# A change to a kernel

A Trainium2 kernel in raw Bass. Each change is traced through the code before it is run; then its result is given, and at the end why.

## The inputs

From the reference program:

~~~python
kernel_name = 'mk_macaron_d4_jaxref_r8_44bd70'
~~~

The reference program's inputs, by name, type and shape:

~~~text
L0_attn_x: float32 [4, 1024, 128]
L0_attn_w_qkv: float32 [384, 128]
L0_attn_b_qkv: float32 [384]
L0_attn_w_out: float32 [128, 128]
L0_attn_b_out: float32 [128]
L0_ffn_w1_w: float32 [512, 128]
L0_ffn_w1_s: float32 [512]
L0_ffn_w2_w: float32 [512, 128]
L0_ffn_w2_s: float32 [512]
L0_ffn_h1_w: float32 [512, 512]
L0_ffn_h1_s: float32 [512]
L0_ffn_h2_w: float32 [512, 512]
L0_ffn_h2_s: float32 [512]
L0_ffn_w3_w: float32 [128, 512]
L0_ffn_w3_s: float32 [128]
L1_attn_in_proj_w: float32 [512, 128]
L1_attn_conv_w: float32 [256, 1, 4]
L1_attn_conv_b: float32 [256]
L1_attn_x_proj_w: float32 [32, 256]
L1_attn_dt_proj_w: float32 [256, 256]
L1_attn_dt_proj_b: float32 [256]
L1_attn_out_proj_w: float32 [128, 256]
L1_attn_A_log: float32 [16]
L1_attn_D_param: float32 [256]
L1_ffn_gate_w: float32 [8, 128]
L1_ffn_gate_b: float32 [8]
L1_ffn_w1: float32 [8, 128, 128]
L1_ffn_b1: float32 [8, 128]
L1_ffn_w2: float32 [8, 128, 128]
L1_ffn_b2: float32 [8, 128]
L1_ffn_w3: float32 [8, 128, 128]
L1_ffn_b3: float32 [8, 128]
L2_attn_in_proj_w: float32 [256, 128]
L2_attn_conv_w: float32 [128, 2]
L2_attn_conv_b: float32 [128]
L2_attn_x_proj_w: float32 [96, 128]
L2_attn_dt_proj_w: float32 [128, 64]
L2_attn_dt_proj_b: float32 [128]
L2_attn_A_log: float32 [128, 16]
L2_attn_Dp: float32 [128]
L2_attn_out_proj_w: float32 [128, 128]
L2_attn_mnorm_g: float32 [128]
L2_attn_mnorm_b: float32 [128]
L2_attn_n1_g: float32 [128]
L2_attn_n1_b: float32 [128]
L2_attn_n2_g: float32 [128]
L2_attn_n2_b: float32 [128]
L2_attn_n3_g: float32 [128]
L2_attn_n3_b: float32 [128]
L2_attn_ffn_w1: float32 [512, 128]
L2_attn_ffn_w2: float32 [128, 512]
L2_attn_fe_w: float32 [128, 128]
L2_attn_fe_b: float32 [128]
L2_ffn_router_w: float32 [128, 8]
L2_ffn_w1: float32 [8, 128, 128]
L2_ffn_w2: float32 [8, 128, 128]
L2_ffn_shared_gate_up: float32 [128, 256]
L2_ffn_shared_down: float32 [128, 128]
L2_ffn_shared_gate_w: float32 [128, 1]
L3_attn_Wq: float32 [128, 128]
L3_attn_Wk: float32 [128, 128]
L3_attn_Wv: float32 [128, 128]
L3_attn_Wp: float32 [128, 128]
L3_attn_bp: float32 [128]
L3_attn_conv_w: float32 [128, 3]
L3_attn_conv_b: float32 [128]
L3_ffn_Wr: float32 [8, 128]
L3_ffn_br: float32 [8]
L3_ffn_W1: float32 [8, 512, 128]
L3_ffn_b1: float32 [8, 512]
L3_ffn_W2: float32 [8, 128, 512]
L3_ffn_b2: float32 [8, 128]
L3_ffn_gamma: float32 [128]
L3_ffn_beta: float32 [128]
~~~

## The kernel

This version passes the check below. Parts that the changes do not touch are left out, as marked.

~~~python
import concourse.bass as bass
from concourse import mybir
from collections import namedtuple
P = 128
T = 4096
NB, S = 4, 1024
C = 512
NC_ = T // C
TILE = 128
TPC = C // TILE
NH, HD = 16, 8
E8 = 8
# ... lines 13 to 18 left out
AX = mybir.AxisListType
# ... lines 20 to 25 left out
N0 = {"q": 0, "qs": 128, "k": 256, "ks": 384, "v": 512, "o": 640}
# ... lines 27 to 48 left out
MATS = {"ident": 0, "heads": 128, "num": 256, "den": 480, "centre": 704, "mask_st": 832, "mask_ts": 960, "pick": 1088}
KEPT_MATS = 704
# ... lines 51 to 54 left out
norm_in norm_stat norm_mean norm_veps norm_pow norm_flat norm_back norm_out norm_lo
wl_in0 wl_in1 wl_hi wl_lo
# ... lines 57 to 63 stand in the diff
native_in bias_mm bias_sum bias_turn bias_out gk_in0 gk_in1
m1_z1 m1_h1 m1_lo1 m1_z2 m1_wt m1_z3 m1_done
# ... lines 66 to 73 left out
Norm = namedtuple("Norm", "at key src ready pair dst free gain bias pace", defaults=(1.0,))
# ... lines 75 to 77 left out
        at = next(part, None)
# ... lines 79 to 82 left out
        at = next(first[2], None)
# ... lines 84 to 88 left out
    out, before = {}, {}
    for i, (_, key, release) in enumerate(sorted(uses, key=lambda u: u[0])):
        place = places[i % len(places)]
        out[key] = (place, before.get(place))
        before[place] = release
        out["end", place] = release
    return out
def build(nc, x_t, w0, w1, w2, w3, n0, n1, n2, n3, rw, cols, rows, mats, rope, zero, out):
    place = [nc.sbuf_base + 63 & ~63]
    def at(name, shape, dt, offset=None):
        size = 2 if dt == BF16 else 4
        for n in shape[1:]:
            size *= n
        where = place[0] if offset is None else offset
        if offset is None:
            place[0] = where + (size + 63 & ~63)
        return nc.alloc_sbuf_tensor_at(name, shape, dt, offset=where)
# ... lines 106 to 110 left out
    X = at("x_res", [P, T], F32)
    colv = at("feature_cols", [P, NCOLS], F32)
    rowv = at("row_consts", [P, NROWS], F32)
    matf = at("const_mats", [P, KEPT_MATS], F32)
# ... lines 115 to 131 left out
    w0n = at("attn0_weights", [P, N0_COLS], F32)
    xn_t = at("normed", [P, 3, C], F32)
    xp_t = at("normed_pairs", [P, 2, 2, C], F32R)
    flat = at("norm_flat", [P, 2, C], F32)
    gr_t = at("gate_scratch", [P, 2, C], F32)
    wlt = at("weight_staging", [P, 2, C], F32)
    main_at = take(22 * SLOT)
    main = at("main_tiles", [P, 22, C], F32, main_at)
# ... lines 140 to 142 left out
    rope_t = at("rope", [P, 2, S], F32, wa + 8 * L0W_COLS)
    v_t = at("v_rows", [P, 8, 176], F32, wa + 8 * L0W_COLS + 8 * S)
# ... lines 145 to 150 stand in the diff
    wb = take(8 * (L1W_COLS + L2W_COLS))
    qs_t = at("q_stacks", [P, 3, 2, S], BF16, wb)
# ... lines 153 to 164 left out
    nat_t = at("spare_nat", [P, 7, C], F32, nat)
# ... lines 166 to 168 left out
    assert place[0] <= 229344, place[0]
    psum = nc.alloc_psum_tensor("banks", [P, 8, C], F32)
# ... lines 171 to 182 stand in the diff
    def chunk(c):
        return X[:, c * C:(c + 1) * C]
    ident = matf[:, 0:P]
    heads = matf[:, MATS["heads"]:MATS["heads"] + P]
    raw, raw_swapped = main[:, 21, :], main[:, 20, :]
    def add_mask(eng, o, side, mask):
        for half in range(2):
            m = (matb if half == side else matb_swapped)[64 * side:64 * side + 64, :]
            c0, c1 = (64 * half, TILE) if mask == 1 else (0, 64 * half + 64)
            z = eng.matmul(o[:, c0:c1], m[:, 0:P], m[:, mask * P + c0:mask * P + c1], start=False, stop=half == 1,
                           tile_position=(64 * side, 0))
        return z
# ... lines 195 to 198 left out
        eng.matmul(o, wh, hi, start=first, stop=False)
        eng.matmul(o, wl, hi, start=False, stop=False)
        return eng.matmul(o, wh, lo, start=False, stop=last)
    on_pe, on_act, on_dve, on_pool, on_sp = [], [], [], [], []
    x_ready = [lambda c=c: (x_in[c], 16) for c in range(NC_)]
    norms, xn_uses = [], []
# ... lines 205 to 207 left out
    def normed(key):
        return s.norm_out, norm_no[key] + 1
# ... lines 210 to 221 left out
        for half in range(2):
# ... lines 223 to 236 left out
        for kind, ne in (("l1", 8), ("l2", 9), ("l3", 8)):
# ... lines 238 to 245 left out
        for kind, ne in (("l1", 8), ("l2", 9), ("l3", 8)):
# ... lines 247 to 269 left out
        out, before = [], {}
# ... lines 271 to 275 left out
    def norm_dst(m):
        return xn(m.key) if m.dst is None else m.dst()
    def pe_norm_in(eng):
        for n, (m, (b, free)) in enumerate(zip(norms, norm_banks())):
            yield m.at
            if free:
# ... lines 282 to 287 stand in the diff
                sl = slice(t * TILE, (t + 1) * TILE)
                z = eng.transpose(psum[:, b, sl], src[:, sl], ident)
            z.then_inc(s.norm_in)
    def dve_norm_stats(eng):
        for n, (m, (b, _)) in enumerate(zip(norms, norm_banks())):
# ... lines 293 to 313 left out
        for n, (m, (b, _)) in enumerate(zip(norms, norm_banks())):
# ... lines 315 to 325 left out
        for n, (m, (b, _)) in enumerate(zip(norms, norm_banks())):
# ... lines 327 to 332 left out
    def act_norm_out(eng):
        for n, (m, (b, _)) in enumerate(zip(norms, norm_banks())):
# ... lines 335 to 340 left out
            if not m.pair or m.dst is not None or m.key in xn_at:
                free = xn_at[m.key][1] if m.dst is None else m.free
# ... lines 343 to 350 left out
        for n, (m, (b, _)) in enumerate(zip(norms, norm_banks())):
# ... lines 352 to 375 left out
    def sp_stage(eng):
        for k, (when, before, dst, src) in enumerate(staged):
            yield when
            if k >= 2:
                eng.wait_ge(s.wl_lo, k - 1)
# ... lines 381 to 383 left out
    def dve_stage(eng):
        for k, (when, before, dst, src) in enumerate(staged):
# ... lines 386 to 392 left out
            eng.tensor_tensor(dst[:, 1, :], tile, hi.bitcast(F32), ALU.subtract).then_inc(s.wl_lo)
    on_sp.append(sp_stage)
    on_dve.append(dve_stage)
    FFN_US = 31.0
    T_FFN = 42.0
    w0_count = stage_weights(3.0, 2.4, lambda: (), in_pieces(w0r, w0, L0W_COLS))
# ... lines 399 to 405 stand in the diff
        plan_ffn(i)
    def w0_parts(name, i):
        return parts(w0r, L0W[name] + i * P)
    def ffn_gate_at(i, f):
        if i % NC_ == 0:
            return ffn_b[i] - 12.0 + 3.0 * f
# ... lines 412 to 423 left out
    def pe_ffn_gated(eng):
        for i in range(len(ffn_b)):
            for f in range(4):
                q = 4 * i + f
                yield ffn_gate_at(i, f)
                if f == 0:
                    eng.wait_ge(*paired(("ffn", i)))
                if i == 0 and f == 0:
# ... lines 432 to 437 stand in the diff
                split_mm(eng, psum[:, 4, :], w0_parts("w1", f), hi, lo, True, True).then_inc(s.ffn_up)
                if q >= 1:
                    eng.wait_ge(s.ffn_g, q)
                split_mm(eng, psum[:, 5, :], w0_parts("w2", f), hi, lo, True, True).then_inc(s.ffn_gt)
    def act_ffn_tanh(eng):
        for i in range(len(ffn_b)):
            for f in range(4):
# ... lines 445 to 447 left out
                if q >= 2:
                    eng.wait_ge(s.ffn_glo, q - 1)
                eng.activation(gate_tile(q), psum[:, 4, :], ACT.Tanh, scale=tanh_cols[:, f:f + 1]).then_inc(s.ffn_tanh)
    def dve_ffn_gated(eng):
        for i in range(len(ffn_b)):
            for f in range(4):
# ... lines 454 to 457 left out
                eng.scalar_tensor_tensor(out=h, in0=h, scalar=1.0, in1=psum[:, 4, :], op0=ALU.add,
                                         op1=ALU.mult).then_inc(s.ffn_mid)
# ... lines 460 to 482 left out
    def pe_ffn_hidden(eng):
        for i, begin in enumerate(ffn_b):
            for o in range(8):
# ... lines 486 to 491 left out
                elif o == 4:
                    eng.wait_ge(s.ffn_lo, 8 * i + 4)
                    if i == 0:
                        eng.wait_ge(s.wl_lo, 10)
                if j >= 2:
                    eng.wait_ge(s.ffn_h, j - 1)
                if o == 4 and i % NC_:
                    eng.wait_ge(s.ffn_done, i)
                if j == 64:
                    eng.wait_ge(s.at_exp, AT_EXPS)
                if j == 65:
                    eng.wait_ge(s.at_acc, AT_ACCS)
# ... lines 504 to 507 left out
                z.then_inc(s.ffn_z)
    def act_ffn_hidden(eng):
        for i, begin in enumerate(ffn_b):
            for o in range(8):
                j = 8 * i + o
                yield begin + FFN_H[o] + 3.0
                eng.wait_ge(s.ffn_z, j + 1)
# ... lines 515 to 521 stand in the diff
                eng.activation(hid_tile(j), psum[:, 6 + o % 2, :], ACT.Gelu, scale=scale).then_inc(s.ffn_h)
    def dve_ffn_lo(eng):
        for i, begin in enumerate(ffn_b):
            for o in range(8):
                j = 8 * i + o
                yield begin + FFN_H[o] + 4.6
                hi, lo = pair_b(o) if o < 4 else pair_c(o - 4)
                eng.wait_ge(s.ffn_h, j + 1)
                eng.tensor_tensor(lo, hid_tile(j), hi.bitcast(F32), ALU.subtract).then_inc(s.ffn_lo)
    def ffn_last_at(i):
        return ffn_b[i + 1] + 10.4 if i % NC_ < NC_ - 1 else ffn_b[i] + FFN_US
    def pe_ffn_last(eng):
        for i in range(len(ffn_b)):
            yield ffn_last_at(i)
            eng.wait_ge(s.ffn_lo, 8 * i + 8)
            if i == 0:
                eng.wait_ge(s.wl_lo, w0_count)
# ... lines 539 to 543 left out
            z.then_inc(s.ffn_w3)
    def dve_ffn_last(eng):
        for i in range(len(ffn_b)):
            yield ffn_last_at(i) + 3.0
            xs = chunk(i % NC_)
            eng.wait_ge(s.ffn_w3, i + 1)
            eng.scalar_tensor_tensor(out=xs, in0=psum[:, 6, :], scalar=s3half[:, :], in1=xs, op0=ALU.mult,
                                     op1=ALU.add).then_inc(s.ffn_done)
    on_pe += [pe_ffn_gated, pe_ffn_hidden, pe_ffn_last]
    on_act += [act_ffn_tanh, act_ffn_ghi, act_ffn_hidden]
    on_dve += [dve_ffn_gated, dve_ffn_glo, dve_ffn_lo, dve_ffn_last]
    Q_PART = (0, 0, 1, 0, 2, 1)
# ... lines 556 to 606 stand in the diff
    def rest_of(g):
        at_ = 256 * (g % 2) + 32
        return gr_t[:, 0, at_:at_ + 16].rearrange("p (h i) -> p h i", h=4)
    def low_of(g):
        at_ = 256 * (g % 2) + 64
        return gr_t[0:32, 0, at_:at_ + 64].bitcast(BF16)
    def q_of(g, h, j0, j1):
        return qs_t[64 * (h % 2):64 * (h % 2) + 64, g % 3, h // 2, j0:j1]
    def k_of(g, h, j0, j1):
        return ks_t[64 * (h % 2):64 * (h % 2) + 64, g % 3, h, j0:j1]
    def turned(t, table):
        return nat_t[:, 2 * (t % 2) + table, :]
    def found(g, half):
        return main[:, 10 + 2 * g + half, :]
    def sp_attn_setup(eng):
        yield 20.0
        eng.dma_start(rope_t[:, :, :], rope).then_inc(s.at_in, 16)
        eng.dma_start(w0n[:, :], n0).then_inc(s.at_in, 16)
        eng.wait_ge(s.at_set, 1)
        for h in range(2):
            for n in range(3):
                row = 64 * h + ROWS_H
                eng.dma_start(ks_t[row:row + 1, n, h:4:2, :], fin_ones[0:2, :]).then_inc(s.at_in, 16)
    def dve_attn_setup(eng):
        yield 12.0
        eng.memset(fin_ones, 1.0)
        eng.memset(ks_t.bitcast(F32)[:, :, :, :], 0.0)
# ... lines 634 to 719 stand in the diff
                                          rowv[:, ROWS["bv"]:ROWS["bv"] + P].rearrange("p (h c) -> p h c", c=HD), ALU.add)
# ... lines 721 to 746 stand in the diff
                                         op1=ALU.add).then_inc(s.ring_free)
    def turns():
# ... lines 749 to 787 stand in the diff
            if g >= 3:
                eng.wait_ge(s.at_score, 48 * (g - 2))
            eng.wait_ge(s.part_out0, 96 * (b + 1))
            eng.wait_ge(s.part_out1, 96 * (b + 1))
            for h in range(2):
                for side, order in ((0, Q_PART), (1, K_PART)):
                    for n, part in enumerate(order):
                        at_ = 64 * h + HD * n
                        src = parts_d[b, side, part].rearrange("(j h d) t -> h d j t", h=2, d=HD)[h, :, 2 * (g % 4):2 * (g % 4) + 2]
                        dst = qs_t[at_:at_ + HD, k, :, :] if side == 0 else ks_t[at_:at_ + HD, k, h:4:2, :]
# ... lines 798 to 800 left out
                              zero.bitcast(BF16).rearrange("p (j t) -> p j t", j=2)).then_inc(stack_in[k], 16)
# ... lines 802 to 906 stand in the diff
                             [(w1r[:, :, 2 * e * P:2 * (e + 2) * P], w1[:, 3 * e * P:3 * (e + 2) * P]
                               .rearrange("p (e k) -> p e k", e=2)[:, :, 0:2 * P]) for e in range(0, E8, 2)])
    w2_count = stage_weights(group_at[GROUPS] + 54.0, 6.0, attn_over,
# ... lines 910 to 918 left out
    def pe_bias(eng):
        yield group_at[GROUPS] + 140.0
        eng.wait_ge(s.native_in, 48)
        eng.wait_ge(s.ring_free, RING_ITEMS)
# ... lines 923 to 973 left out
        at_ = 32 * GRID[k]
# ... lines 975 to 983 left out
        for n, (when, kind, key) in enumerate(gated):
# ... lines 985 to 1007 left out
        for n, (when, kind, key) in enumerate(gated):
# ... lines 1009 to 1015 left out
        for n, (when, kind, key) in enumerate(gated):
# ... lines 1017 to 1023 left out
    def dve_gates(eng):
        step, pows = 0, 0
        for n, (when, kind, key) in enumerate(gated):
# ... lines 1027 to 1030 left out
            begin = step
# ... lines 1032 to 1145 left out
        for n, (when, kind, key) in enumerate(gated):
# ... lines 1147 to 1168 left out
        for u, (when, key, e, _) in enumerate(spread):
# ... lines 1170 to 1178 left out
    def plan_moe(key, kind, c, begin, xp_release, keep=None):
        at_ = begin - 32.0
# ... lines 1181 to 1204 left out
        for cc, begin in enumerate(m1_at):
# ... lines 1206 to 1208 left out
        for cc, begin in enumerate(m1_at):
# ... lines 1210 to 1218 left out
        for k, cc, e, when in m1_items(0.0):
# ... lines 1220 to 1233 left out
        for k, cc, e, when in m1_items(1.2):
# ... lines 1235 to 1244 left out
        for k, cc, e, when in m1_items(3.0):
# ... lines 1246 to 1250 left out
        for k, cc, e, when in m1_items(5.4):
# ... lines 1252 to 1264 left out
        for k, cc, e, when in m1_items(6.8):
# ... lines 1266 to 1274 left out
        for k, cc, e, when in m1_items(9.6):
# ... lines 1276 to 1288 left out
        for cc, begin in enumerate(m1_at):
# ... lines 1290 to 1316 left out
        x_ready[c] = lambda i=i: ma_dve(i, "x")
# ... lines 1318 to 1323 left out
    MA_STEP = {name: (bank, after) for bank, uses in MA_BANKS.items() for name, after, _, _ in uses}
    ma_bank = {}
    for bank, uses in MA_BANKS.items():
# ... lines 1327 to 1329 left out
        before = ma_bank[i, name][1]
        return {2: (s.m1_h1, 64), 3: (s.m1_h1, 64), 4: (s.m1_wt, 64), 5: (s.m1_wt, 64),
                6: (s.m1_done, 8)}[MA_STEP[name][0]] if before is None else before
    def pe_ma_front(eng, chunks):
        for i in chunks:
            for name in ("in0", "in1", "gate0", "gate1"):
                bank, after = MA_STEP[name]
# ... lines 1337 to 1390 left out
    def pe_ma_back(eng, chunks):
        for i in chunks:
# ... lines 1393 to 1403 left out
            for k, x in enumerate((xc0, xc1)):
                for half in range(2):
                    w = N1["x"] + k * 32 + half * 16
                    z = eng.matmul(psum[32 * half:32 * half + 16, 6, :], w1n[:, w:w + 16], x, start=k == 0, stop=k == 1,
                                   tile_position=(0, 32 * half))
# ... lines 1409 to 1502 left out
    def m2_items(after, shared=0.0):
        for cc, begin in enumerate(m2_at):
# ... lines 1505 to 1507 left out
        for k, cc, e, when in m2_items(0.0):
# ... lines 1509 to 1535 left out
        for k, cc, e, when in m2_items(1.0):
# ... lines 1537 to 1545 left out
        for k, cc, e, when in m2_items(2.4):
# ... lines 1547 to 1558 left out
        for k, cc, e, when in m2_items(5.0, 1.0):
# ... lines 1560 to 1572 left out
        for cc, begin in enumerate(m2_at):
# ... lines 1574 to 1623 left out
        for name, after, who, step in MISC:
# ... lines 1625 to 1647 left out
        x_ready[c] = lambda i=i: mb_dve(i, "x")
    def pe_mb(eng, chunks):
        for i in chunks:
            for name, after, _, _ in MISC:
                yield mb_at[i] + after
                bank = misc_bank(i, name)
# ... lines 1654 to 1809 left out
        for q, i, n, when in state_items(0.0):
# ... lines 1811 to 1819 left out
        for q, i, n, when in state_items(-1.6):
# ... lines 1821 to 1832 left out
        for q, i, n, when in state_items(0.3):
# ... lines 1834 to 1839 left out
        for q, i, n, when in state_items(1.4):
# ... lines 1841 to 1849 left out
        for q, i, n, when in state_items(3.2):
# ... lines 1851 to 1855 left out
        for q, i, n, when in state_items(0.6):
# ... lines 1857 to 1864 left out
        for q, i, n, when in state_items(1.8):
# ... lines 1866 to 1871 left out
        for q, i, n, when in state_items(3.5):
# ... lines 1873 to 1877 left out
        for q, i, n, when in state_items(6.8):
# ... lines 1879 to 1912 left out
        for cc, begin in enumerate(m3_at):
# ... lines 1914 to 1922 left out
        for j, cc, e, f, when in m3_blocks(0.0):
# ... lines 1924 to 1939 left out
        for j, cc, e, f, when in m3_blocks(1.2):
# ... lines 1941 to 1952 left out
        for j, cc, e, f, when in m3_blocks(2.9):
# ... lines 1954 to 1958 left out
        for j, cc, e, f, when in m3_blocks(4.2):
# ... lines 1960 to 1973 left out
        for j, cc, e, f, when in m3_blocks(5.1):
# ... lines 1975 to 1983 left out
        for j, cc, e, f, when in m3_blocks(6.1):
# ... lines 1985 to 1992 left out
        for cc, begin in enumerate(m3_at):
# ... lines 1994 to 2018 left out
        for half in range(2):
# ... lines 2020 to 2162 left out
    norms.sort(key=lambda m: m.at)
# ... lines 2164 to 2208 left out
    bq, bk, bv = np.split(g["L0_attn_b_qkv"], 3)
# ... lines 2210 to 2242 left out
    num = (i % 32 < 8) & (band == 96 + 8 * (i // 32) + i % 32)
    den = (i % 32 == 8) & (band >= 96 + 8 * (i // 32)) & (band < 104 + 8 * (i // 32))
# ... lines 2245 to 2265 left out
~~~

## The check

Each version is built for the chip and then run in the instruction-level simulator with its race detector on. The run must end, and the outputs must be finite and agree with the reference within bounds. A version can fail by a data race, a semaphore race, a deadlock, NaN or inf, wrong values, a read of memory that it has not written, or a refusal by the build. The simulator fills memory that was never written with NaN and refuses most reads of bytes that still belong to an earlier tile. The race detector takes semaphore waits and drains, with what follows from them, as order. Queue order serves between TensorE's matmuls and transposes, except in the row-tile case below; on another engine it does not order a compute instruction's write after an earlier compute instruction's read, whatever the distance. It also counts as data races, when nothing orders them, two engines on one PSUM bank and 32-partition quadrant, reads included; two matmuls from different row tiles of one tiling mode into one bank and quadrant; and two Pool instructions in which different Q7 cores both read or both write the same 16 partitions, the cores being counted from each operand's start partition. A wait on an engine's compute instruction covers its earlier compute instructions. Most reads of SBUF or PSUM bytes last written under another tensor's name are refused, padding included.

## Change 1, to the kernel above

~~~diff
--- before.py
+++ after.py
@@ -57,7 +57,7 @@
 ffn_up ffn_tanh ffn_mid ffn_gt ffn_g ffn_ghi ffn_glo ffn_z ffn_h ffn_lo ffn_w3 ffn_done
 at_set at_in at_full at_hi at_rest at_mid at_parts part_out0 part_out1 stack_in0 stack_in1 stack_in2
 ring_pe ring_free at_top shift_out shift_in0 shift_in1 shift_in2
-at_score at_exp at_pv at_acc
+at_score at_exp at_pv at_acc found_out0 found_out1 den_in den_rec rec_out rec_in num_in num_rec
 nat_in ones_set neg_exp neg_ready
 gate_mm gate_step gate_pow gate_turn gate_out
 gt_in0 gt_in1 gt_in2 gt_in3 gt_in4 gt_in5
@@ -145,6 +145,7 @@
     spare_a = wa + 8 * L0W_COLS + 8 * S + 8 * 176 * 4
     was_r = at("spare_a_pair", [P, 2, C], F32R, spare_a)
     was = at("spare_a", [P, 3, C], F32, spare_a)
+    v2_t = at("v_rows_odd", [P, 8, 176], F32, spare_a)
     assert spare_a + 3 * SLOT <= wa + 65536
     wa_t = at("mamba_tiles", [P, 32, C], F32, wa)
     w3r = at("moe3_weights", [P, E8, 2, L3W_COLS], F32R, wa)
@@ -171,12 +172,15 @@
     gates_d = nc.dram_tensor("gates_d", [6 * NC_, 9 * C], F32, kind="Internal").ap()
     parts_d = nc.dram_tensor("parts_d", [NB, 2, 3, P, S], BF16, kind="Internal").ap()
     shift_d = nc.dram_tensor("shift_d", [NB, NH, 8, TILE], BF16, kind="Internal").ap()
+    found_d = nc.dram_tensor("found_d", [NB, 2, NH, 32, C], F32, kind="Internal").ap()
+    rec_d = nc.dram_tensor("rec_d", [NB, 2, NH, C], F32, kind="Internal").ap()
     s = Sems(*[nc.alloc_semaphore(name) for name in SEMS])
     x_in = [s.x_in0, s.x_in1, s.x_in2, s.x_in3, s.x_in4, s.x_in5, s.x_in6, s.x_in7]
     gt_in = [s.gt_in0, s.gt_in1, s.gt_in2, s.gt_in3, s.gt_in4, s.gt_in5]
     wl_in = [s.wl_in0, s.wl_in1]
     part_out = [s.part_out0, s.part_out1]
     stack_in = [s.stack_in0, s.stack_in1, s.stack_in2]
+    found_out = [s.found_out0, s.found_out1]
     shift_in = [s.shift_in0, s.shift_in1, s.shift_in2]
     def col(name, i=0):
         return colv[:, COLS[name] + i:COLS[name] + i + 1]
@@ -282,6 +286,8 @@
                 eng.wait_ge(*free)
             elif b:
                 eng.wait_ge(s.gate_step, GATE_STEPS["l1"])
+            if m.key == ("ffn", NC_):
+                eng.wait_ge(s.at_exp, SCORES_IN_0)
             eng.wait_ge(*m.ready())
             src = m.src()
             for t in range(TPC):
@@ -399,7 +405,7 @@
     ffn_b = [T_FFN + FFN_US * i for i in range(NC_)]
     def plan_ffn(i):
         c, key = i % NC_, ("ffn", i)
-        begin = ffn_b[i] - 40.0 if i % NC_ == 0 else ffn_b[i] - FFN_US - 16.0
+        begin = ffn_b[i] - (28.0 if i else 40.0) if i % NC_ == 0 else ffn_b[i] - FFN_US - 16.0
         norms.append(Norm(begin, key, lambda: chunk(c), x_ready[c], lambda: (s.ffn_gt, 4 * i + 4), None, None, None, None))
         x_ready[c] = lambda: (s.ffn_done, i + 1)
     for i in range(NC_):
@@ -432,6 +438,7 @@
                     eng.wait_ge(s.wl_lo, 2)
                 if q == 32:
                     eng.wait_ge(s.at_exp, AT_EXPS)
+                    eng.wait_ge(s.ring_free, RING_ODD)
                 if q >= 1:
                     eng.wait_ge(s.ffn_mid, q)
                 hi, lo = pair_of(("ffn", i))
@@ -515,7 +522,8 @@
                 if j >= 2:
                     eng.wait_ge(s.ffn_lo, j - 1)
                 if j == 64:
-                    eng.wait_ge(s.ring_free, RING_ITEMS)
+                    eng.wait_ge(s.found_out0, 64 * NB)
+                    eng.wait_ge(s.found_out1, 64 * NB)
                 hi = (pair_b(o) if o < 4 else pair_c(o - 4))[0]
                 scale = col("h1s" if o < 4 else "h2s", o % 4)
                 eng.activation(hi, psum[:, 6 + o % 2, :], ACT.Gelu, scale=scale)
@@ -556,51 +564,55 @@
     K_PART = (0, 1, 0, 2, 0, 1)
     ROWS_H = 6 * HD
     GROUPS = 4 * NB
-    GROUP_US = 31.0
+    GROUP_US = 27.0
+    SEARCH_LEAD = GROUP_US + 16.0
+    PROJ_LEAD = 2 * GROUP_US + 40.0
     T_AT = ffn_b[-1] + FFN_US + 4.0
     group_at = [T_AT + GROUP_US * g for g in range(GROUPS + 1)]
-    HEAD_US = 0.62
-    ITEM_US = 0.7
     AT_EXPS, AT_PVS, AT_ACCS = 48 * GROUPS, 12 * GROUPS, 2 * GROUPS
-    fin = gr_t[:, 1, :]
-    fin_ones = fin.bitcast(BF16)
-    for b in range(NB):
-        for half in range(2):
-            c = 2 * b + half
-            at_ = group_at[4 * b] - (108.0 if b else 126.0) + (14.0 if b else 31.0) * half
-            free = (lambda b=b, half=half: (s.ring_free, ring_no["v", b - 1, half] + 1)) if b else (lambda: (s.wl_lo, w0_count))
-            norms.append(Norm(at_, ("at", c), lambda c=c: chunk(c), x_ready[c], None, lambda half=half: wlt[:, half, :], free,
-                              None, None))
-    SEARCH = []
-    for i in range(8):
-        per, k0 = (2, 2, 1, 1)[i % 4], C * (i // 4)
-        if i >= 4:
-            SEARCH += [(i, side, side + 2 * j, 1, 0, C) for j in range(2) for side in range(2)]
-        SEARCH += [(i, side, side + 2 * j, per, k0, (i + 1) * TILE) for j in range(0, 2, per) for side in range(2)]
+    fin_ones = gr_t[:, 1, :].bitcast(BF16)
+    den_t, rec_t = gr_t[:, 1, 0:64], gr_t[:, 1, 64:128]
+    num_t, recs_t = wlt[:, 0, :], wlt[:, 1, :]
+    at_tiles = [wlt[:, 0, :], wlt[:, 1, :], xn_t[:, 0, :], xn_t[:, 1, :], xn_t[:, 2, :], nat_t[:, 4, :], nat_t[:, 5, :],
+                nat_t[:, 6, :]]
+    for c in range(NC_):
+        at_ = ffn_b[c + 1] + 27.0 if c < NC_ - 2 else ffn_b[NC_ - 1] + (17.0, 36.0)[c - NC_ + 2]
+        free = (lambda: (s.wl_lo, w0_count)) if c < 2 else None if c < 5 else \
+            (lambda: (s.ffn_glo, 4 * NC_)) if c < 7 else (lambda: (s.ffn_lo, 8 * NC_))
+        norms.append(Norm(at_, ("at", c), lambda c=c: chunk(c), x_ready[c], None, lambda c=c: at_tiles[c], free, None, None))
+    SEARCH = [(i, 0, 2, 0, (i + 1) * TILE) for i in range(2)] + \
+        [(i, j, 1, 0, (i + 1) * TILE) for i in range(2, 4) for j in range(2)]
+    SEARCH += [n for i in range(4, 8) for n in [(i, j, 1, 0, C) for j in range(2)] +
+               [(i, j, (2, 2, 1, 1)[i - 4], C, (i + 1) * TILE) for j in range(0, 2, (2, 2, 1, 1)[i - 4])]]
+    search_us = [0.0]
+    for _, _, per, k0, k1 in SEARCH:
+        search_us.append(search_us[-1] + 0.12 + 2 * per * (k1 - k0) / 960.0)
+    search_us = [GROUP_US * u / search_us[-1] for u in search_us]
+    found_at = [[group_at[g] + GROUP_US * (0.293, 1.0)[half] + 4.0 for half in range(2)] for g in range(GROUPS)]
     items = []
     for b in range(NB):
         begin = group_at[4 * b]
         for half in range(2):
             for side in range(2):
-                for table in range(2):
-                    items.append((begin - 94.0 + 14.0 * half + 4.8 * side + 2.4 * table, ("proj", b, half, side, table)))
-            items.append((begin + 1.5 + 1.2 * half, ("v", b, half)))
-            last = group_at[4 * b + 4] + 4.0 + 13.0 * half
-            items += [(last, ("den", b, half)), (last + 0.1, ("num", b, half)), (last + 9.0, ("out", b, half))]
+                items.append((begin - PROJ_LEAD + 14.0 * half + 4.8 * side, ("proj", b, half, side)))
+            items.append((begin - 16.0 + 2.0 * half, ("v", b, half)))
+            items.append((found_at[4 * b + 3][half] + 19.0, ("out", b, half)))
     for g in range(GROUPS):
-        begin = group_at[g] - 45.0
-        items += [(begin + ITEM_US * n, ("search", g, n)) for n in range(len(SEARCH))]
-        items.append((begin + ITEM_US * len(SEARCH) + 2.0, ("turn", g)))
+        begin = group_at[g] - SEARCH_LEAD
+        items += [(begin + search_us[n], ("search", g, n)) for n in range(len(SEARCH))]
+        items.append((begin + GROUP_US + 2.0, ("turn", g)))
     items.sort()
-    pairs_of = {}
-    for when, key in items:
-        if key[0] == "search":
-            pairs_of.setdefault((key[1], key[2] // 2), when)
-    items.sort(key=lambda item: (pairs_of[item[1][1], item[1][2] // 2] if item[1][0] == "search" else item[0], item[1]))
     ring_no = {key: n for n, (_, key) in enumerate(items)}
     RING_ITEMS = len(items)
-    def ring_bank(n):
-        return psum[:, 1 + n % 3, :]
+    ring_slot, ring_before, slot_used = [], [], {}
+    for n, (_, key) in enumerate(items):
+        slot = 0 if key[:2] in (("proj", 0), ("out", NB - 1)) or n == 0 else 1 - ring_slot[-1]
+        ring_slot.append(slot)
+        ring_before.append(slot_used.get(slot))
+        slot_used[slot] = n
+    RING_ODD = slot_used[1] + 1
+    def ring_bank(n, side=0):
+        return psum[:, 1 + 2 * ring_slot[n] + side, :]
     def best_of(g):
         at_ = 256 * (g % 2)
         return gr_t[:, 0, at_:at_ + 32].rearrange("p (h i) -> p h i", h=4)
@@ -634,86 +646,77 @@
         yield 18.0
         eng.memset(qs_t.bitcast(F32)[:, :, :, :], 0.0)
         eng.memset(v_t[:, :, :], 1.0).then_inc(s.at_set)
+    def v_of(b):
+        return (v_t, v2_t)[b % 2]
     def pe_ring(eng):
         for n, (when, key) in enumerate(items):
             yield when
-            if n >= 3:
-                eng.wait_ge(s.ring_free, n - 2)
+            if ring_before[n] is not None:
+                eng.wait_ge(s.ring_free, ring_before[n] + 1)
+            elif ring_slot[n]:
+                eng.wait_ge(s.ffn_mid, 4 * NC_)
             bank = ring_bank(n)
             kind = key[0]
             if kind == "proj":
-                _, b, half, side, table = key
+                _, b, half, side = key
                 if n == 0:
                     eng.wait_ge(s.at_in, 128)
-                if side == 0 and table == 0:
+                if side == 0:
                     eng.wait_ge(*normed(("at", 2 * b + half)))
-                c0 = N0[("q", "qs", "k", "ks")[2 * side + table]]
-                z = eng.matmul(bank, w0n[:, c0:c0 + P], wlt[:, half, :], start=True, stop=True)
+                for table in range(2):
+                    c0 = N0[("q", "qs", "k", "ks")[2 * side + table]]
+                    z = eng.matmul(ring_bank(n, table), w0n[:, c0:c0 + P], at_tiles[2 * b + half], start=True, stop=True)
             elif kind == "v":
                 _, b, half = key
                 for t in range(TPC):
-                    z = eng.matmul(bank[:, t * TILE:(t + 1) * TILE], wlt[:, half, t * TILE:(t + 1) * TILE],
+                    z = eng.matmul(bank[:, t * TILE:(t + 1) * TILE], at_tiles[2 * b + half][:, t * TILE:(t + 1) * TILE],
                                    w0n[:, N0["v"]:N0["v"] + P], start=True, stop=True)
             elif kind == "search":
                 _, g, m = key
-                if m % 2:
-                    continue
                 if m == 0:
                     eng.wait_ge(stack_in[g % 3], 416 * (g // 3 + 1))
-                if n >= 2:
-                    eng.wait_ge(s.ring_free, n - 1)
-                i, _, h0, per, k0, k1 = SEARCH[m]
+                i, j0, per, k0, k1 = SEARCH[m]
                 diag, width = k1 == (i + 1) * TILE, k1 - k0
                 for j in range(per):
                     for side in range(2):
-                        o, h = ring_bank(n + side)[:, j * width:(j + 1) * width], h0 + 2 * j + side
-                        z = eng.matmul(o, q_of(g, h, i * TILE, (i + 1) * TILE), k_of(g, h, k0, k1), start=True,
-                                       stop=not diag, tile_position=(64 * side, 0))
-                        if j == per - 1 and not diag:
-                            z.then_inc(s.ring_pe)
+                        h = 2 * (j0 + j) + side
+                        z = eng.matmul(ring_bank(n, side)[:, j * width:(j + 1) * width], q_of(g, h, i * TILE, (i + 1) * TILE),
+                                       k_of(g, h, k0, k1), start=True, stop=not diag, tile_position=(64 * side, 0))
                     if diag:
                         for side in range(2):
-                            z = add_mask(eng, ring_bank(n + side)[:, (j + 1) * width - TILE:(j + 1) * width], side, 1)
-                            if j == per - 1:
-                                z.then_inc(s.ring_pe)
-                continue
+                            z = add_mask(eng, ring_bank(n, side)[:, (j + 1) * width - TILE:(j + 1) * width], side, 1)
             elif kind == "turn":
                 g = key[1]
                 eng.wait_ge(s.at_top, g + 1)
                 z = eng.matmul(bank[0:32, 0:TILE], gr_t[:, 0, 256 * (g % 2):256 * (g % 2) + 32], ident, start=True, stop=True)
-            elif kind == "out":
-                _, b, half = key
-                eng.wait_ge(s.ring_free, ring_no["num", b, half] + 1)
-                z = eng.matmul(bank, w0n[:, N0["o"]:N0["o"] + P], fin, start=True, stop=True)
             else:
                 _, b, half = key
-                eng.wait_ge(s.at_acc, 2 * (4 * b + 3) + half + 1)
-                for g in range(4):
-                    c0 = MATS[kind] + 96 - 32 * g
-                    z = eng.matmul(bank, matf[:, c0:c0 + P], found(g, half), start=g == 0, stop=g == 3)
+                eng.wait_ge(s.num_rec, 2 * b + half + 1)
+                z = eng.matmul(bank, w0n[:, N0["o"]:N0["o"] + P], num_t, start=True, stop=True)
             z.then_inc(s.ring_pe)
     def dve_ring(eng):
         for n, (when, key) in enumerate(items):
             yield when + 1.2
             bank = ring_bank(n)
             kind = key[0]
-            eng.wait_ge(s.ring_pe, n + 2 if kind == "search" and key[2] % 2 == 0 else n + 1)
+            eng.wait_ge(s.ring_pe, n + 1)
             if kind == "proj":
-                _, b, half, side, table = key
+                _, b, half, side = key
                 t = 4 * b + 2 * half + side
-                if t >= 2 and table == 0:
+                if t >= 2:
                     eng.wait_ge(s.at_parts, t - 1)
-                name = ("bq", "bqs", "bk", "bks")[2 * side + table]
-                eng.scalar_tensor_tensor(out=turned(t, table), in0=bank, scalar=col(name),
-                                         in1=rope_t[:, table, half * C:half * C + C], op0=ALU.add,
-                                         op1=ALU.mult).then_inc(s.ring_free)
+                for table in range(2):
+                    z = eng.scalar_tensor_tensor(out=turned(t, table), in0=ring_bank(n, table),
+                                                 scalar=col(("bq", "bqs", "bk", "bks")[2 * side + table]),
+                                                 in1=rope_t[:, table, half * C:half * C + C], op0=ALU.add, op1=ALU.mult)
+                z.then_inc(s.ring_free)
             elif kind == "v":
                 _, b, half = key
                 if half == 0:
-                    eng.wait_ge(s.at_set, 1)
-                    if b:
-                        eng.wait_ge(s.at_pv, 48 * b)
-                rows_v = v_t[:, half * TPC:(half + 1) * TPC, 0:NH * 9].rearrange("p t (h c) -> p t h c", c=9)
+                    eng.wait_ge(s.at_set, 1 + b % 2)
+                    if b >= 2:
+                        eng.wait_ge(s.at_pv, 48 * (b - 1))
+                rows_v = v_of(b)[:, half * TPC:(half + 1) * TPC, 0:NH * 9].rearrange("p t (h c) -> p t h c", c=9)
                 for t in range(TPC):
                     v = eng.tensor_tensor(rows_v[:, t, :, 0:HD],
                                           bank[:, t * TILE:(t + 1) * TILE].rearrange("p (h c) -> p h c", c=HD),
@@ -721,26 +724,19 @@
                 v.then_inc(s.ring_free)
             elif kind == "search":
                 _, g, m = key
-                i, side, h0, per, k0, k1 = SEARCH[m]
+                i, j0, per, k0, k1 = SEARCH[m]
                 if m == 0 and g >= 2:
                     eng.wait_ge(s.shift_out, 16 * g)
-                heads_ = slice(h0, h0 + 2 * per - 1, 2)
-                o = best_of(g)[:, heads_, i] if k0 == 0 else rest_of(g)[:, heads_, i - 4]
-                eng.tensor_reduce(o, bank[:, 0:per * (k1 - k0)].rearrange("p (n c) -> p n c", n=per), AX.X,
+                b0 = 1 + 2 * ring_slot[n]
+                o = best_of(g)[:, :, i] if k0 == 0 else rest_of(g)[:, :, i - 4]
+                eng.tensor_reduce(o.rearrange("p (n s) -> p s n", s=2)[:, :, j0:j0 + per],
+                                  psum[:, b0:b0 + 2, 0:per * (k1 - k0)].rearrange("p s (n c) -> p s n c", n=per), AX.X,
                                   ALU.max).then_inc(s.ring_free)
                 if m == len(SEARCH) - 1:
                     eng.wait_ge(s.ring_free, n + 1)
                     eng.tensor_tensor(best_of(g)[:, :, 4:8], best_of(g)[:, :, 4:8], rest_of(g), ALU.max).then_inc(s.at_top)
             elif kind == "turn":
                 eng.tensor_scalar(low_of(key[1]), bank[0:32, 0:TILE], -1.0, None, ALU.mult).then_inc(s.ring_free)
-            elif kind == "den":
-                _, b, half = key
-                if 2 * b + half:
-                    eng.wait_ge(s.ring_pe, ring_no["out", (2 * b + half - 1) // 2, 1 - half] + 1)
-                eng.reciprocal(fin, bank).then_inc(s.ring_free)
-            elif kind == "num":
-                eng.wait_ge(s.ring_free, n)
-                eng.tensor_tensor(fin, bank, fin, ALU.mult).then_inc(s.ring_free)
             else:
                 xs = chunk(2 * key[1] + key[2])
                 eng.scalar_tensor_tensor(out=xs, in0=bank, scalar=col("bo"), in1=xs, op0=ALU.add,
@@ -749,39 +745,39 @@
         for b in range(NB):
             for half in range(2):
                 for side in range(2):
-                    yield 4 * b + 2 * half + side, b, half, side, group_at[4 * b] - 94.0 + 14.0 * half + 4.8 * side + 2.4
-    def dve_turned(eng):
+                    yield 4 * b + 2 * half + side, b, half, side, group_at[4 * b] - PROJ_LEAD + 14.0 * half + 4.8 * side
+    def pool_turned(eng):
         for t, b, half, side, when in turns():
             t0, t1 = turned(t, 0), turned(t, 1)
-            yield when + 3.0
-            eng.wait_ge(s.ring_free, ring_no["proj", b, half, side, 1] + 1)
+            yield when + 3.4
+            eng.wait_ge(s.ring_free, ring_no["proj", b, half, side] + 1)
             eng.tensor_tensor(t0, t0, t1, ALU.add).then_inc(s.at_full)
-            yield when + 5.0
+            yield when + 6.0
             eng.wait_ge(s.at_hi, t + 1)
             eng.tensor_tensor(t1, t0, parts_t[:, t % 2, 0, :], ALU.subtract).then_inc(s.at_rest)
-            yield when + 7.0
+            yield when + 9.0
             eng.wait_ge(s.at_mid, t + 1)
             eng.tensor_tensor(parts_t[:, t % 2, 2, :], t1, parts_t[:, t % 2, 1, :], ALU.subtract).then_inc(s.at_parts)
     def act_turned(eng):
         for t, b, half, side, when in turns():
-            yield when + 4.0
+            yield when + 5.0
             eng.wait_ge(s.at_full, t + 1)
             if t >= 2:
                 eng.wait_ge(part_out[t % 2], 48 * (t // 2))
             eng.activation(parts_t[:, t % 2, 0, :], turned(t, 0), ACT.Copy).then_inc(s.at_hi)
-            yield when + 6.0
+            yield when + 7.6
             eng.wait_ge(s.at_rest, t + 1)
             eng.activation(parts_t[:, t % 2, 1, :], turned(t, 1), ACT.Copy).then_inc(s.at_mid)
     def sp_turned(eng):
         for t, b, half, side, when in turns():
-            yield when + 8.2
+            yield when + 10.6
             eng.wait_ge(s.at_parts, t + 1)
             for part in range(3):
                 eng.dma_start(parts_d[b, side, part, :, half * C:half * C + C],
                               parts_t[:, t % 2, part, :]).then_inc(part_out[t % 2], 16)
     def sp_stacks(eng):
         for g in range(GROUPS):
-            yield group_at[g] - 62.0
+            yield group_at[g] - 2 * GROUP_US + 1.0
             b, k = g // 4, g % 3
             if g == 0:
                 eng.wait_ge(s.at_in, 128)
@@ -802,105 +798,161 @@
     def sp_shifts(eng):
         for g in range(GROUPS):
             b, k = g // 4, g % 3
-            yield group_at[g] - 45.0 + ITEM_US * len(SEARCH) + 4.5
+            yield group_at[g] - SEARCH_LEAD + GROUP_US + 4.5
             heads_ = shift_d[b, 4 * (g % 4):4 * (g % 4) + 4]
             eng.wait_ge(s.ring_free, ring_no["turn", g] + 1)
             eng.dma_start(heads_.rearrange("h i s -> (h i) s"), low_of(g)).then_inc(s.shift_out, 16)
-            yield group_at[g] - 45.0 + ITEM_US * len(SEARCH) + 6.5
+            yield group_at[g] - SEARCH_LEAD + GROUP_US + 7.0
             eng.wait_ge(s.shift_out, 16 * (g + 1))
             for h in range(2):
                 row = 64 * h + ROWS_H
                 eng.dma_start(qs_t[row:row + 1, k, :, :],
                               heads_.rearrange("(j h) i s -> h j (i s)", h=2)[h:h + 1]).then_inc(shift_in[k], 16)
-    def weighed_heads(g):
-        n = 0
-        for half in range(2):
-            for i in range(TPC * (half + 1)):
-                for h in range(4):
-                    yield 48 * g + n, group_at[g] + HEAD_US * n, half, i, h, max(0, i * TILE - half * C), i >= TPC * half
-                    n += 1
+    WEIGHED, weigh_us = [], 0.0
+    for half in range(2):
+        for i in range(TPC * (half + 1)):
+            for h in range(4):
+                q0 = max(0, i * TILE - half * C)
+                WEIGHED.append((half, i, h, q0, i >= TPC * half, weigh_us))
+                weigh_us += 0.12 + 0.00083 * (C - q0)
+    def weighed_heads():
+        for g in range(GROUPS):
+            for n, (half, i, h, q0, diag, _) in enumerate(WEIGHED):
+                yield 48 * g + n, g, group_at[g] + GROUP_US * WEIGHED[n - n % 2][5] / weigh_us, half, i, h, q0, diag
+    score_at, score_before, score_used = [], [], {5: -2, 6: -1}
+    for e in range(AT_EXPS):
+        if e == 24:
+            score_used[0] = -1
+        if e == AT_EXPS - 32:
+            SCORES_IN_0 = score_used.pop(0) + 1
+        bank = min(score_used, key=score_used.get)
+        score_at.append(bank)
+        score_before.append(score_used[bank])
+        score_used[bank] = e
+    WEIGHT_TILES = 12
     def weight_tile(e):
-        return main[:, e % 10, :]
-    def score_bank(e):
-        return psum[:, 4 + e % 3, :]
+        k = e % WEIGHT_TILES
+        return main[:, k if k < 10 else 8 + k, :]
     def pe_scores(eng):
-        for g in range(GROUPS):
-            for e, when, half, i, h, q0, diag in weighed_heads(g):
-                if e % 2:
-                    continue
-                yield when
-                if e % 48 == 0:
-                    eng.wait_ge(shift_in[g % 3], 32 * (g // 3 + 1))
-                if e >= 2:
-                    eng.wait_ge(s.at_exp, e - 1)
+        for e, g, when, half, i, h, q0, diag in weighed_heads():
+            yield when
+            if e % 48 == 0:
+                eng.wait_ge(shift_in[g % 3], 32 * (g // 3 + 1))
+            if score_before[e] >= 0:
+                eng.wait_ge(s.at_exp, score_before[e] + 1)
+            elif score_at[e] == 0:
+                eng.wait_ge(*normed(("at", NC_ - 1)))
+            else:
+                eng.wait_ge(s.ffn_g, 4 * NC_)
+                eng.wait_ge(s.ffn_done, NC_)
+            side, o = h % 2, psum[:, score_at[e], :]
+            z = eng.matmul(o[:, 0:C - q0], k_of(g, h, i * TILE, (i + 1) * TILE), q_of(g, h, half * C + q0, half * C + C),
+                           start=True, stop=not diag, tile_position=(64 * side, 0))
+            if diag:
+                z = add_mask(eng, o[:, 0:TILE], side, 2)
+            z.then_inc(s.at_score)
+    def act_exp(eng):
+        for e, g, when, half, i, h, q0, diag in weighed_heads():
+            yield when + 1.0 + 0.6 * (e % 2)
+            if e == 0:
+                eng.wait_ge(s.ffn_z, 8 * NC_)
+            if e == 10:
+                eng.wait_ge(s.ffn_w3, NC_)
+            if e >= WEIGHT_TILES and e % 4 == 0:
+                eng.wait_ge(s.at_pv, (e - WEIGHT_TILES) // 4 + 1)
+            eng.wait_ge(s.at_score, e + 1)
+            eng.activation(weight_tile(e)[:, 0:C - q0], psum[:, score_at[e], 0:C - q0], ACT.Exp,
+                           scale=HD ** -0.5).then_inc(s.at_exp)
+    def pe_rows(eng):
+        for e, g, when, half, i, h, q0, diag in weighed_heads():
+            if h < 3:
+                continue
+            yield when + (4.4 if i == 0 else 2.6)
+            a = 2 * g + half
+            if i == 0:
+                if a:
+                    eng.wait_ge(s.at_acc, a)
                 else:
-                    eng.wait_ge(s.ffn_g, 4 * NC_)
                     eng.wait_ge(s.ffn_h, 8 * NC_)
-                for side in range(2):
-                    z = eng.matmul(score_bank(e + side)[:, 0:C - q0], k_of(g, h + side, i * TILE, (i + 1) * TILE),
-                                   q_of(g, h + side, half * C + q0, half * C + C), start=True, stop=not diag,
-                                   tile_position=(64 * side, 0))
-                    if not diag:
-                        z.then_inc(s.at_score)
-                if diag:
-                    for side in range(2):
-                        add_mask(eng, score_bank(e + side)[:, 0:TILE], side, 2).then_inc(s.at_score)
-    def act_exp(eng):
-        for g in range(GROUPS):
-            for e, when, half, i, h, q0, diag in weighed_heads(g):
-                yield when + 1.0
-                if e == 0:
-                    eng.wait_ge(s.ffn_z, 8 * NC_)
-                if e >= 10 and e % 2 == 0:
-                    eng.wait_ge(s.at_pv, (e - 10) // 4 + 1)
-                eng.wait_ge(s.at_score, e + 2 - e % 2)
-                eng.activation(weight_tile(e)[:, 0:C - q0], score_bank(e)[:, 0:C - q0], ACT.Exp,
-                               scale=HD ** -0.5).then_inc(s.at_exp)
-    def pe_rows(eng):
-        for g in range(GROUPS):
-            for e, when, half, i, h, q0, diag in weighed_heads(g):
-                if h < 3:
-                    continue
-                yield when + (4.4 if i == 0 else 2.6)
-                a = 2 * g + half
-                if i == 0:
-                    if a:
-                        eng.wait_ge(s.at_acc, a)
-                    else:
-                        eng.wait_ge(s.ffn_done, NC_)
-                    if g % 4 == 0 and half == 0:
-                        eng.wait_ge(s.ring_free, ring_no["v", g // 4, 1] + 1)
-                eng.wait_ge(s.at_exp, e + 1)
-                for k in range(4):
-                    c9 = 9 * (4 * (g % 4) + k)
-                    y = eng.matmul(psum[32 * k:32 * k + 32, 7, q0:C], v_t[:, i, c9:c9 + 32],
-                                   weight_tile(e - 3 + k)[:, 0:C - q0], start=i == 0, stop=i == TPC * (half + 1) - 1,
-                                   tile_position=(0, 32 * k))
-                y.then_inc(s.at_pv)
-    def dve_acc(eng):
+                if g % 4 == 0 and half == 0:
+                    eng.wait_ge(s.ring_free, ring_no["v", g // 4, 1] + 1)
+            eng.wait_ge(s.at_exp, e + 1)
+            for k in range(4):
+                c9 = 9 * (4 * (g % 4) + k)
+                y = eng.matmul(psum[32 * k:32 * k + 32, 7, q0:C], v_of(g // 4)[:, i, c9:c9 + 32],
+                               weight_tile(e - 3 + k)[:, 0:C - q0], start=i == 0, stop=i == TPC * (half + 1) - 1,
+                               tile_position=(0, 32 * k))
+            y.then_inc(s.at_pv)
+    def act_found(eng):
         for g in range(GROUPS):
             for half in range(2):
-                a = 2 * g + half
-                yield group_at[g] + HEAD_US * (16, 48)[half] + 3.4
+                yield found_at[g][half]
                 eng.wait_ge(s.at_pv, 12 * g + (4, 12)[half])
                 if g >= 4:
-                    eng.wait_ge(s.ring_pe, ring_no["num", g // 4 - 1, half] + 1)
-                elif a == 0:
+                    eng.wait_ge(found_out[half], 64 * (g // 4))
+                elif g == 0 and half == 0:
                     eng.wait_ge(s.ffn_w3, NC_)
-                eng.tensor_copy(found(g % 4, half), psum[:, 7, :]).then_inc(s.at_acc)
-    on_sp += [sp_attn_setup, sp_turned, sp_stacks, sp_shifts]
-    on_dve += [dve_attn_setup, dve_ring, dve_turned, dve_acc]
-    on_act += [act_turned, act_exp]
+                eng.activation(found(g % 4, half), psum[:, 7, :], ACT.Copy).then_inc(s.at_acc)
+    def sp_found(eng):
+        for g in range(GROUPS):
+            for half in range(2):
+                b, k = g // 4, 2 * (g // 4) + half
+                when = found_at[g][half]
+                yield when + 1.2
+                eng.wait_ge(s.at_acc, 2 * g + half + 1)
+                eng.dma_start(found_d[b, half, 4 * (g % 4):4 * (g % 4) + 4], found(g % 4, half)).then_inc(found_out[half], 16)
+                if g % 4 < 3:
+                    continue
+                yield when + 4.6
+                eng.wait_ge(found_out[half], 64 * (b + 1))
+                eng.dma_start(den_t, found_d[b, half, :, HD, :].rearrange("h (j c) -> h j c", c=64)).then_inc(s.den_in, 16)
+                if k:
+                    eng.wait_ge(s.ring_pe, ring_no["out", (k - 1) // 2, (k - 1) % 2] + 1)
+                else:
+                    eng.wait_ge(s.ring_pe, ring_no["v", 0, 1] + 1)
+                eng.dma_start(num_t, found_d[b, half, :, 0:HD, :]).then_inc(s.num_in, 16)
+                yield when + 9.0
+                eng.wait_ge(s.den_rec, k + 1)
+                eng.dma_start(rec_d[b, half].rearrange("h (j c) -> h j c", c=64), rec_t).then_inc(s.rec_out, 16)
+                yield when + 12.2
+                eng.wait_ge(s.rec_out, 16 * (k + 1))
+                eng.dma_start(recs_t, rec_d[b, half][:, None, :].broadcast_to([NH, HD, C])).then_inc(s.rec_in, 16)
+    def halves_of_batches():
+        for b in range(NB):
+            for half in range(2):
+                yield 2 * b + half, found_at[4 * b + 3][half]
+    def dve_found(eng):
+        for k, when in halves_of_batches():
+            yield when + 7.8
+            eng.wait_ge(s.den_in, 16 * (k + 1))
+            if k:
+                eng.wait_ge(s.rec_out, 16 * k)
+            eng.reciprocal(rec_t, den_t).then_inc(s.den_rec)
+    def pool_found(eng):
+        for k, when in halves_of_batches():
+            yield when + 16.0
+            eng.wait_ge(s.num_in, 16 * (k + 1))
+            eng.wait_ge(s.rec_in, 16 * (k + 1))
+            eng.tensor_tensor(num_t, num_t, recs_t, ALU.mult).then_inc(s.num_rec)
+    def pool_attn_setup(eng):
+        yield group_at[0] + 10.0
+        eng.wait_ge(s.ffn_w3, NC_)
+        eng.wait_ge(s.at_set, 1)
+        eng.memset(v2_t[:, :, :], 1.0).then_inc(s.at_set)
+    on_sp += [sp_attn_setup, sp_turned, sp_stacks, sp_shifts, sp_found]
+    on_dve += [dve_attn_setup, dve_ring, dve_found]
+    on_act += [act_turned, act_exp, act_found]
+    on_pool += [pool_turned, pool_found, pool_attn_setup]
     on_pe += [pe_ring, pe_scores, pe_rows]
     for c in range(NC_):
         x_ready[c] = lambda c=c: (s.ring_free, ring_no["out", c // 2, c % 2] + 1)
-    ffn_b += [group_at[GROUPS] + 32.0 + FFN_US * i for i in range(NC_)]
+    ffn_b += [group_at[GROUPS] + 14.0 + FFN_US * i for i in range(NC_)]
     for i in range(NC_, 2 * NC_):
         plan_ffn(i)
     T_B = ffn_b[-1] + FFN_US
     NORM_SWITCH = T_B + 10.0
     def attn_over():
-        return (s.at_score, AT_EXPS), (s.ring_free, ring_no["v", NB - 1, 1] + 1)
+        return (s.at_score, AT_EXPS), (s.ring_free, RING_ITEMS)
     w1_by_expert = w1.rearrange("p (e l k) -> p e l k", e=E8, l=3)
     w2_by_expert = w2[:, 0:L2W_GU].rearrange("p (e l k) -> p e l k", e=E8, l=2)
     w1_count = stage_weights(group_at[GROUPS] + 30.0, 6.0, attn_over,
~~~

### Trace

**1. Hunks in order.**
- Semaphores `found_out0/1`, `den_in`, `den_rec`, `rec_out`, `rec_in`, `num_in`, `num_rec` are added.
- `v2_t` overlays `spare_a`. DRAM `found_d` and `rec_d` are new.
- Norm `("ffn", 8)` waits for `SCORES_IN_0` and starts 28 before `ffn_b[8]`.
- q == 32 gains `ring_free >= RING_ODD`. Act at j == 64 waits for both `found_out` at 256.
- Attention norms go to eight `at_tiles`.
- The ring has two slots of two banks (1,2 and 3,4). Scores use banks 5, 6 and for a time 0.
- Turning moves to Pool. `found` goes through DRAM for the denominators.
- There are twelve weight tiles, including `main` 18 and 19.
- `attn_over` now waits for `RING_ITEMS`.

**2. Space and `v2_t`.** The size is 8*176*4 = 5632 bytes, against three 2048-byte tiles. Pool's memset waits for `ffn_w3 >= 8`, so the last FFN matmuls have read the pair. V of b=1 waits for `at_set >= 2`; Pool increments only after seeing 1, so no increment race. Does b=3 overwrite live rows? It waits for `at_pv >= 96`, the end of batch 1; b=2 waits for 48, the end of batch 0. The highest column read is 135+32 = 167, below 176, and the memset wrote it.

**3. Ring slots.** `("proj", 0, ...)` stays in slot 0, then slots alternate, and the last outs use slot 0. Every reuse waits for `ring_before[n] + 1`. The first slot-1 use waits for `ffn_mid >= 32`; DVE's mid also follows the tanh read of bank 4. Could this block PE before it issues gate q=31? The first search is at T_AT-43 = `ffn_b[7]`-8. The time of `ffn_gate_at(7, 3)` is left out. The norm for i=7 starts at `ffn_b[7]`-47, which suits gates earlier than -8, but this stays unprinted. Nothing printed shows a cycle.

**4. Search.** Widths: i=0 is 2*128, i=1 is 2*256, i=2 is 384, i=3 is 512; for i=4..7 the far parts are 256, 512, 384, 512. All fit one bank. Side 0 goes to the first bank and side 1 to the next, so different row tiles never share a bank. Only the last matmul increments, and the Trainium skill (TensorE) says matmuls complete in program order. The reduce reads `[P,2,per,w]` and writes head 2n+s through `"p (n s) -> p s n"`, matching `h = 2 * (j0 + j) + side`. VectorE with one PSUM input is legal.

**5. Turning on Pool.** All operands are in SBUF. The add waits for `ring_free`, the first subtract for `at_hi`, the second for `at_mid`. Is `turned(t)` overwritten early? DVE waits for `at_parts >= t-1`, which turn t-2 raises, after Act's reads. Part 2 of `parts_t` is protected through `at_hi`, since Act first waited for `part_out`. All Pool operands start at partition 0, so each core keeps its partitions.

**6. Scores.** Banks begin `{5: -2, 6: -1}`. e=0 takes 5 and e=1 takes 6, after `ffn_g` and `ffn_done`. e=24 takes bank 0 after `normed(("at", 7))`. Later e waits for `at_exp` of the bank's previous user. At e=736 bank 0 is popped, and the FFN norm waits for that last use. Its PE time is `group_at[16]`-14, e=736 is at about -19, so the scores are ahead in the queue. Two row tiles into one bank are separated by the exp wait.

**7. Weight tiles.** e=12 waits for `at_pv >= 1`, which freed tiles 0 to 3. Tiles 10 and 11 are `main` 18 and 19, clear of `found` (10 to 17) and of 20 and 21. Their first use waits for `ffn_w3 >= 8`. Can PE queue too many scores ahead of rows? A score blocked behind row e needs an exp of at least e+9, so a score near e+11. The narrowest tiles advance about 0.29 each: 2.6/0.29 gives nine from e-1, so about e+8. For i=0 the delay of 4.4 over wider tiles gives about six. The order is feasible.

**8. Accumulators.** `act_found` waits for pv 4 or 12 of its group. Half 0 is copied at 7.9+4 = 11.9, and the next i=0 row is at 13.7. Exps queued before it reach about e=20, needing only row 11. The last copy at +4.0 waits for pv 192; PE places that row at about +2.02, just behind q=32 at +2.0. Q=32 needs `at_exp` 768, and exps 764 to 767 need only pv 189, so it does not depend on the row behind it.

**9. Found, denominators, product.** Four DMAs give 64 per half and batch. Row 32k+d becomes head 4g+k, row d; HD=8 holds the sum from the ones column. `num_t` holds row 8h+d, the order the removed matmuls with the `num` matrix made. Shapes `[128,512]` against `[16,8,512]` differ, but the passing DMA of `fin_ones[0:2, :]` into a three-dimensional view already showed equal counts accepted.
- `den_t` k+1 is loaded after SP's own wait for `den_rec` k+1.
- `rec_t` is rewritten after `rec_out` 16k.
- `num_t` and `recs_t` are rewritten after `ring_pe` of the previous out, which followed `num_rec`.
- For k=0, `ring_pe` of v(0,1) protects the normed input in `wlt`.
- The DRAM reads follow full counts, as the Trainium skill (DMA) requires.
- `fin_ones` readers ended at `at_in` 128, awaited earlier on SP.

**10. Normed tiles.** `wlt` waits for `w0_count`. Tiles c=5,6 wait for `ffn_glo`, c=7 for `ffn_lo`. Tiles 2 to 4 are `xn_t` with `free` None; the handling and any FFN use of `xn_t` are left out. FFN norms use pairs in `xp_t`, so no conflict is printed. Each V matmul reads its own tile, and no later at-norm shares it.

**11. Handover to the second FFN.** Bank 4 is covered by `RING_ODD`: the final outs are in slot 0. Bank 5 is covered by `at_exp`, bank 7 by `at_acc`. Act's j=64 write waits for all found DMAs; the last is queued at +5.2, with `ffn_b[8]` at +14. Weight staging into `wlt` waits for `RING_ITEMS`, and the last out is at +23 against staging at +30. `gate_tile` is unprinted; if it touches `gr_t` row 1, the old `fin` needed the same protection through ring completion.

**12. Weighing.** No printed line gives a race, a wrong index or a wait cycle. The riskiest new access is the reuse of `num_t` and `recs_t` across halves, closed by `eng.wait_ge(s.ring_pe, ring_no["out", (k - 1) // 2, (k - 1) % 2] + 1)`. The residual doubt is the unprinted gate time behind `ffn_mid >= 32`, and the tile aliases. The forecast is a pass.

Verdict before the run: it passes the check (chance of passing: 72 in 100).

### Result

The version deadlocked.

~~~text
DeadlockException: Deadlock detected!
simulate(): machine quiescent with 25 timeline(s) still parked — deadlock:
  core 0 I-21619: parked on SemWait { wait: SyncWait { sync_type: semaphore, id: 155, ant_name: Some("at_score"), wait_mode: sem_ge_imm, wait_value: Some(25), wait_reg: None }, receive_overhead_ns: 8 }
  core 0 I-258: parked on SemWait { wait: SyncWait { sync_type: semaphore, id: 149, ant_name: Some("ring_free"), wait_mode: sem_ge_imm, wait_value: Some(50), wait_reg: None }, receive_overhead_ns: 0 }
  core 0 I-30021: parked on SemWait { wait: SyncWait { sync_type: semaphore, id: 151, ant_name: Some("shift_out"), wait_mode: sem_ge_imm, wait_value: Some(32), wait_reg: None }, receive_overhead_ns: 7 }
  core 0 I-40139: parked on SemWait { wait: SyncWait { sync_type: semaphore, id: 149, ant_name: Some("ring_free"), wait_mode: sem_ge_imm, wait_value: Some(52), wait_reg: None }, receive_overhead_ns: 35 }
[cut]
~~~

## Trying a fix

`ring_free` 50 is `turn` of g=1 (item 49), awaited by `sp_shifts`; 52 is `("proj", 1, 0, 0)` (item 51), awaited by `pool_turned`. `shift_out` 32 fits DVE at `search` (2, 0), item 47. That search starts at `group_at[0]` + 11, but turn 1 is at + 13, because the change stretches a search over the whole `GROUP_US`. DVE needs shift 1, whose turn DVE itself handles later. PE's item 49 waits for `ring_free` 48, so the score of e=24 at + 13.5 never issues: `at_score` 25. Only shift g-2 guards the two-deep `best_of` and `low_of`, so the count must be `16 * (g - 1)`. Moving the turn earlier would leave the needless wait and disturb the new schedule. No other printed `shift_out` wait has this slip.

~~~diff
--- before.py
+++ after.py
@@ -727,5 +727,5 @@
                 i, j0, per, k0, k1 = SEARCH[m]
                 if m == 0 and g >= 2:
-                    eng.wait_ge(s.shift_out, 16 * g)
+                    eng.wait_ge(s.shift_out, 16 * (g - 1))
                 b0 = 1 + 2 * ring_slot[n]
                 o = best_of(g)[:, :, i] if k0 == 0 else rest_of(g)[:, :, i - 4]
~~~

Search g now needs only shift g-2, issued long before. That shift follows its turn, so PE has read `best_of` and the DMA has read `low_of`. SP waits for each shift before issuing the next, so no later increment fills the count or races. The remaining risk is a second fault hidden behind this one: e=24 waits for `normed(("at", 7))`, whose left-out PE steps must precede it, and later batches and the handover have not run. Chance of passing: 77 in 100.

The patched version passed the check.

The pass confirms the one-line count and that no hidden fault fails the check; the patched version was not run on a chip. The patch cures the fault and gives up nothing of the change: shift g-2 still guards the buffers that group g overwrites. "whose left-out PE steps must precede it" is a guess at lines not printed, and the pass shows no block there.

## Why change 1 failed

A wait on an in-order queue must not depend on an item that stands later in that queue. `eng.wait_ge(s.shift_out, 16 * g)` always asked for one shift too many. In the passing kernel this did no harm: SEARCH had 40 entries at 0.7, so the turn stood at 30.0 and the next search at 31.0. A chip would hang too: the Trainium skill (Debugging Trainium Hangs) names an unsatisfiable set of semaphore waits as a cause.

The trace in hindsight. No step visited `eng.wait_ge(s.shift_out, 16 * g)`. Step 4 traced widths, banks and the reduce of the same branch but passed over the wait above it. Step 3's "Nothing printed shows a cycle" is false; it came after testing only slot reuse and `ffn_mid`. No step compared the time of a turn with that of the next group's first search.

The printed diff removes a spacing of 31.0 with a turn at 28 + 2.0, and adds a spacing of 27.0 with a turn at 27.0 + 2.0. Comparing those two pairs shows the order reversed, for every group that has a successor. The wait is a context line in the search hunk, so its text did not change, while the order it relied on did.

Step 12's "No printed line gives a race, a wrong index or a wait cycle" is false: the printed lines give a wait cycle. Step 12 placed the remaining doubt in the gate time and tile aliases; the fault lay elsewhere, and the patched version passed with both untouched. The times of e=736 near -19 and of the last row at +2.02 hold.

To carry over. When a change alters the spacing that sorts work onto an in-order queue, recheck each unchanged wait in that queue with the new positions: the item that leads to its increment must not stand behind it. For a buffer alternating by `g % 2`, the wait needs only group g-2.
